# A change to a kernel

A Trainium2 kernel in Tile. Each change is traced through the code before it is run; then its result is given, and at the end why.

## The inputs

From the reference program:

~~~python
kernel_name = 'mk_hybrid_d1_jaxref_r4_0a2a10'
~~~

The reference program's inputs, by name, type and shape:

~~~text
L0_attn_a_x: float32 [4, 1024, 256]
L0_attn_a_W_in: float32 [3, 256, 256]
L0_attn_a_b_in: float32 [3, 256]
L0_attn_a_params_log: float32 [3, 256]
L0_attn_a_W_mid: float32 [2, 256, 256]
L0_attn_a_b_mid: float32 [2, 256]
L0_attn_a_w1_w: float32 [256, 256]
L0_attn_a_w1_b: float32 [256]
L0_attn_a_w2_w: float32 [256, 256]
L0_attn_a_w2_b: float32 [256]
L0_attn_a_ln_g: float32 [256]
L0_attn_a_ln_b: float32 [256]
L0_attn_b_Wq: float32 [512, 256]
L0_attn_b_Wkv_down: float32 [64, 256]
L0_attn_b_Wk_up: float32 [512, 64]
L0_attn_b_Wv_up: float32 [512, 64]
L0_attn_b_Wo: float32 [256, 512]
L0_ffn_weight: float32 [256, 256]
L0_ffn_bias: float32 [256]
L0_ffn_so_conv_w: float32 [64, 4]
L0_ffn_so_conv_b: float32 [64]
L0_ffn_so_gamma: float32 [64]
L0_ffn_so_beta: float32 [64]
L0_ffn_so_lin_w: float32 [256, 64]
L0_ffn_so_lin_b: float32 [256]
L0_ffn_si_conv_w: float32 [64, 4]
L0_ffn_si_conv_b: float32 [64]
L0_ffn_si_gamma: float32 [64]
L0_ffn_si_beta: float32 [64]
L0_ffn_si_lin_w: float32 [256, 64]
L0_ffn_si_lin_b: float32 [256]
~~~

## The kernel

This version passes the check below. Parts that the changes do not touch are left out, as marked.

~~~python
import math
from contextlib import ExitStack, nullcontext
from itertools import chain
import concourse.bass as bass
import concourse.tile as tile
from concourse import mybir
from concourse._compat import with_exitstack
from concourse.masks import make_identity
F32 = mybir.dt.float32
I32 = mybir.dt.int32
F32R = mybir.dt.float32r
BF16 = mybir.dt.bfloat16
# ... lines 13 to 17 left out
P = 128
B = 4
T = 1024
D = 256
KD = D // P
TPB = T // P
NT = B * TPB
NBLK = B * T // 512
HEADS = 8
HD = 64
PAIRS = HEADS // 2
TOPK = 32
EPS = 1e-5
V_BIN = 0
V_PAR = 6
V_BMID = 12
# ... lines 34 to 39 left out
NV = 27
# ... lines 41 to 56 left out
def exp_exact(nc, pool, x, n, tag):
    def new(s, dt=F32):
        return pool.tile([P, n], dt, tag=f"{tag}_{s}", name=f"{tag}_{s}")
    xc, k, f, q, p2, out = new("x"), new("k"), new("f"), new("q"), new("p", I32), new("o")
    nc.vector.tensor_scalar(xc, x, -87.0, 88.0, ALU.max, ALU.min)
    nc.vector.tensor_scalar(k, xc, 1.0 / math.log(2.0), 12582912.0, ALU.mult, ALU.add)
    nc.vector.tensor_scalar(k, k, 12582912.0, None, ALU.subtract)
    nc.vector.scalar_tensor_tensor(f, k, -0.693359375, xc, ALU.mult, ALU.add)
    nc.vector.scalar_tensor_tensor(f, k, 2.12194440054690583e-4, f, ALU.mult, ALU.add)
    nc.vector.tensor_scalar(q, f, 1.0 / math.factorial(7), None, ALU.mult)
    for i in range(6, 0, -1):
        nc.vector.scalar_tensor_tensor(q, q, 1.0 / math.factorial(i), f, ALU.add, ALU.mult)
    nc.vector.tensor_scalar(p2, k, 127.0, 8388608.0, ALU.add, ALU.mult)
    nc.vector.scalar_tensor_tensor(out, q, 1.0, p2.bitcast(F32), ALU.add, ALU.mult)
    return out
def cos_sin(nc, pool, theta, n):
# ... lines 73 to 75 left out
    nc.vector.tensor_scalar(k, theta, 1.0 / (2.0 * math.pi), 12582912.0, ALU.mult, ALU.add)
    nc.vector.tensor_scalar(k, k, 12582912.0, None, ALU.subtract)
# ... lines 78 to 80 left out
    nc.vector.scalar_tensor_tensor(z, k, -c1, theta, ALU.mult, ALU.add)
    nc.vector.scalar_tensor_tensor(z, k, -c2, z, ALU.mult, ALU.add)
    nc.vector.scalar_tensor_tensor(z, k, -c3, z, ALU.mult, ALU.add)
# ... lines 84 to 86 left out
    for i in (9, 7, 5, 3):
        sign = 1.0 if i % 4 == 1 else -1.0
        nc.vector.scalar_tensor_tensor(s, s, sign / math.factorial(i), z2, ALU.add, ALU.mult)
    nc.vector.scalar_tensor_tensor(s, s, 1.0, z, ALU.add, ALU.mult)
    nc.vector.tensor_scalar(c, z2, 1.0 / math.factorial(12), None, ALU.mult)
    for i in (10, 8, 6, 4, 2):
        sign = 1.0 if i % 4 == 0 else -1.0
        nc.vector.scalar_tensor_tensor(c, c, sign / math.factorial(i), z2, ALU.add, ALU.mult)
    nc.vector.tensor_scalar(c, c, 1.0, None, ALU.add)
    for _ in range(2):
        nc.vector.scalar_tensor_tensor(t, s, -2.0, s, ALU.mult, ALU.mult)
        nc.vector.scalar_tensor_tensor(s, s, 2.0, c, ALU.mult, ALU.mult)
        last = nc.vector.tensor_scalar(c, t, 1.0, None, ALU.add).ins
    return c, s, last
def layer_norm(nc, pool, tag, views, rstd=None, shift=None):
# ... lines 102 to 106 left out
    for i, v in enumerate(views):
        st = pool.tile([P, 6], F32, tag=f"{tag}_st", name=f"{tag}_st", bufs=4)
        nc.vector.bn_stats(st, v)
        nc.vector.bn_aggr(mv[:, i, :], st)
    rsqrt(nc, pool, tag, mv[:, :, 1], rstd)
    nc.vector.scalar_tensor_tensor(shift, mv[:, :, 0], -1.0, rstd, ALU.mult, ALU.mult)
    return rstd, shift
def normalized_t(nc, pool, psum, tag, ptag, views, rstd, shift, ident):
    pt = psum.tile([P, KD, len(views) * P], ptag, "pt")
    for i in range(len(views)):
        xn = pool.tile([P, D], F32, tag="fx_xn", name="xn", bufs=2)
        nc.scalar.activation(xn, views[i], AF.Identity, bias=shift[:, i : i + 1], scale=rstd[:, i : i + 1])
        for k in range(KD):
            nc.tensor.transpose(pt[:, k, i * P : (i + 1) * P], xn[:, k * P : (k + 1) * P], ident)
    return pt
def warm(nc, pool, func):
    t = pool.tile([P, 1], F32, tag="warm", name="warm")
    nc.gpsimd.memset(t, 0.0)
    nc.scalar.activation(t, t, func)
def split(nc, hi, lo, src):
    last = nc.scalar.copy(hi, src).ins
    nc.vector.tensor_tensor(lo, src, hi.bitcast(F32), ALU.subtract)
    return last
def products(nc, dst, pairs, start=True, stop=True):
# ... lines 131 to 141 stand in the diff
        nc = self.nc = tc.nc
        self.ident, self.vecs, self.brow, self.psum = ident, vecs, brow, psum
        cp = ctx.enter_context(tc.tile_pool(name="lru_c", bufs=1))
        self.sp = ctx.enter_context(tc.tile_pool(name="lru_s", bufs=2))
        self.wp = ctx.enter_context(tc.tile_pool(name="lru_w", bufs=1))
# ... lines 147 to 194 stand in the diff
                else:
# ... lines 196 to 210 stand in the diff
        rstd, shift = layer_norm(nc, self.sp, "lx", xs)
        for j in range(2):
            r = slice(2 * j, 2 * j + 2)
            pt = normalized_t(nc, self.sp, self.psum, "lx", "pt", xs[r], rstd[:, r], shift[:, r], self.ident)
            last = split(nc, *(v[:, :, j * 256 : (j + 1) * 256] for v in xnt), pt)
# ... lines 216 to 245 stand in the diff
        nc.vector.tensor_tensor(hi, ui, cc, ALU.mult)
# ... lines 247 to 268 stand in the diff
        n = len(tiles) * P
        ot, zt = bufs or self.buffers()
# ... lines 271 to 281 stand in the diff
            for k in range(KD):
                nc.tensor.matmul(
                    pz, w[:, k, 2, c * P : (c + 1) * P], ot[:, k, :], start=(k == 0), stop=(k == KD - 1)
                )
            last_gelu = nc.scalar.activation(zt[:, c, :], pz, AF.Gelu, bias=vecs[:, V_B1 + c : V_B1 + c + 1])
        self.last_gelu = last_gelu.ins
        yield
        for c in range(KD):
            pz = self.psum.tile([P, 512], tag, "pz2")[:, 0:n]
            for k in range(KD):
                nc.tensor.matmul(
                    pz, w[:, k, 3, c * P : (c + 1) * P], zt[:, k, :], start=(k == 0), stop=(k == KD - 1)
                )
            nc.vector.scalar_tensor_tensor(
                ot[:, c, :], pz, vecs[:, V_B2 + c : V_B2 + c + 1], ot[:, c, :], ALU.add, ALU.add
            )
        yield
        pys = []
        for j in range(len(tiles) // 2):
            py = self.psum.tile([P, 2, D], "pu" if tag == "pu" else "py", "py")
            for i in range(2):
                tk = slice((2 * j + i) * P, (2 * j + i + 1) * P)
                for k in range(KD):
                    nc.tensor.transpose(py[:, i, k * P : (k + 1) * P], ot[:, k, tk], self.ident)
            pys += [py[:, 0, :], py[:, 1, :]]
        rstd, shift = layer_norm(nc, sp, f"ly{len(tiles)}", pys)
        gain, base = self.brow[:, 0, :], self.brow[:, 1, :]
        for q, tile_q in enumerate(tiles):
            xt = xs[tile_q]
            yn = sp.tile([P, D], F32, tag="yn", name="yn", bufs=3)
            if last:
                nc.gpsimd.tensor_tensor(xt, xt, base, ALU.add)
            self.last_yn = nc.scalar.activation(
                yn, pys[q], AF.Identity, bias=shift[:, q : q + 1], scale=rstd[:, q : q + 1]
            ).ins
            if last:
                engine = nc.vector if bufs else nc.gpsimd
                engine.tensor_tensor(yn, yn, gain, ALU.mult)
                engine.tensor_tensor(xt, xt, yn, ALU.add)
            else:
                nc.gpsimd.tensor_tensor(yn, yn, gain, ALU.mult)
                nc.gpsimd.tensor_tensor(yn, yn, base, ALU.add)
                nc.gpsimd.tensor_tensor(xt, xt, yn, ALU.add)
        yield
class Ffn:
    def __init__(self, tag, tc, bp, x, w):
# ... lines 328 to 331 left out
        self.bst = bp.tile([P, NBLK + 1, 6], F32, tag="bst", name=f"bst_{tag}", bufs=2)
        self.counted = 0
        self.dram, self.turned, self.full = None, {}, {}
    def head(self, blk, sp, psum, ptag, pairs=(0, 1), xtag="fx", ttag="ft"):
        nc, w = self.nc, self.w
        if blk not in self.norm:
            self.norm[blk] = self.bp.tile([P, 2, 4], F32, tag=f"norm{blk}", name=f"norm{blk}_{self.tag}")
            self.xc[blk] = self.bp.tile([P, 512], F32, tag=f"xc{blk}", name=f"xc{blk}_{self.tag}")
        norm = self.norm[blk]
        tiles = slice(2 * pairs[0], 2 * pairs[-1] + 2)
        tokens = slice(256 * pairs[0], 256 * pairs[-1] + 256)
        n = 256 * len(pairs)
        layer_norm(
            nc, sp, f"fx{len(pairs)}", self.x[blk * 4 : blk * 4 + 4][tiles], norm[:, 0, tiles], norm[:, 1, tiles]
        )
        yield
        tt = sp.tile([P, KD, 512], F32, tag=ttag, name="ft", bufs=1 if ttag == "ft" else 2)[:, :, 0:n]
        for i, j in enumerate(pairs):
            r = slice(2 * j, 2 * j + 2)
            xs = self.x[blk * 4 + 2 * j : blk * 4 + 2 * j + 2]
            pt = normalized_t(nc, sp, psum, xtag, ptag, xs, norm[:, 0, r], norm[:, 1, r], w.ident)
            nc.scalar.copy(tt[:, :, i * 256 : (i + 1) * 256], pt)
            yield
        if self.dram:
            if blk not in self.turned:
                self.turned[blk] = self.dram.tile([P, KD, 512], F32, tag=f"tt{blk}", name=f"tt{blk}")
            nc.sync.dma_start(self.turned[blk][:, :, tokens], tt)
        pc = psum.tile([P, 512], ptag, "pc")[:, 0:n]
        for k in range(KD):
            nc.tensor.matmul(pc[k * 64 : (k + 1) * 64, :], w.cw[:, k, :], tt[:, k, :], start=True, stop=True)
        c = self.xc[blk][:, tokens]
        self.convolved = nc.scalar.activation(c, pc, AF.Identity, bias=w.vecs[:, V_CB : V_CB + 1]).ins
        nc.vector.bn_stats(self.bst[:, self.counted, :], c)
        self.counted += 1
        yield
# ... lines 367 to 383 left out
    def load(self, blk, sp, tag="ta"):
# ... lines 385 to 392 left out
    def ahead(self, blk, sp, psum, tag):
        nc = self.nc
        tt = self.load(blk, sp)
        self.full[blk] = self.dram.tile([P, 4, D], F32, tag=f"pf{blk}", name=f"pf{blk}")
        for j in range(2):
            pf = psum.tile([P, 2, D], tag, "pfa")
# ... lines 399 to 406 left out
        return self.nc.scalar.activation(x, x, AF.Gelu, bias=self.bt, scale=self.bs).ins
    def tile(self, i, sp, psum, tags, out=None, fast=False, parts=None, tt=None):
# ... lines 409 to 411 left out
        blk, tk = i // 4, slice((i % 4) * P, (i % 4 + 1) * P)
        full = None
        if blk in self.full:
            full = sp.tile([P, D], F32, tag="full", name="full")
            nc.sync.dma_start(full, self.full[blk][:, i % 4, :])
        pl = psum.tile([P, 2, D], tags[0], "pl")
        self.logits_product(pl, i)
# ... lines 419 to 425 left out
        for s in range(2):
            self.ordered(nc.vector.max, m8[:, s, 0, :], pl[:, s, :])
        nc.gpsimd.tensor_scalar(nm, m8[:, :, 0, 0], -1.0, 0.0, ALU.mult, ALU.add)
        for s in range(2):
            nc.scalar.activation(
                ex[:, s, :], pl[:, s, :], AF.Exp, bias=nm[:, s : s + 1], accum_out=ssum[:, s : s + 1]
            )
            self.last_exp = nc.scalar.activation(e8[:, s, :], m8[:, s, 0, :], AF.Exp, bias=nm[:, s : s + 1]).ins
# ... lines 434 to 440 left out
        pool.tensor_tensor(ex, ex, wk, ALU.subtract)
# ... lines 442 to 445 left out
        norm = self.norm[blk]
        if full is not None:
            nc.vector.scalar_tensor_tensor(full, full, rs[:, 0:1], ex[:, 0, :], ALU.mult, ALU.mult)
            ob = full
        else:
            if tt is not None:
                pf = psum.tile([P, D], tags[2], "pf")
                self.full_product(pf, tt, q)
            else:
                xn = sp.tile([P, D], F32, tag="fxn", name="fxn")
                with self.tc.issue_after(self.convolved):
                    nc.scalar.activation(
                        xn, x, AF.Identity, bias=norm[:, 1, q : q + 1], scale=norm[:, 0, q : q + 1]
                    )
                pf = self.product(sp, psum, tags, xn, None, parts)
            ob = sp.tile([P, D], F32, tag="ob", name="ob")
            nc.scalar.mul(ob, pf, rs[:, 0:1])
            pool.tensor_tensor(ob, ob, ex[:, 0, :], ALU.mult)
        yield
        xg = sp.tile([P, D], F32, tag="xg", name="xg", bufs=2)
        sc = sp.tile([P, 2], F32, tag="sc", name="sc")
        pool.tensor_scalar(sc, norm[:, :, q], rs[:, 1:2], 0.0, ALU.mult, ALU.add)
        nc.scalar.activation(xg, x, AF.Identity, bias=sc[:, 1:2], scale=sc[:, 0:1])
        pool.tensor_tensor(xg, xg, ex[:, 1, :], ALU.mult)
        nc.gpsimd.tensor_tensor(x, x, ob, ALU.add)
        pi = self.product(sp, psum, tags, xg, w.bias, parts)
        if out is None or fast:
            nc.vector.tensor_tensor(x, x, pi, ALU.add)
        else:
            yi = sp.tile([P, D], F32, tag="yi", name="yi")
# ... lines 476 to 482 stand in the diff
            ins = make(*args).ins
        self.last_topk = ins if self.keep else None
    def product(self, sp, psum, tags, v, bias, parts):
        nc, w = self.nc, self.w
        px = psum.tile([P, KD, P], tags[1], "px")
        for k in range(KD):
            nc.tensor.transpose(px[:, k, :], v[:, k * P : (k + 1) * P], w.ident)
        dst = psum.tile([P, D], tags[2], "pf")
        if bias is not None:
            nc.tensor.matmul(dst, w.ones, bias, start=True, stop=False)
        if parts:
            vt = [sp.tile([P, KD, P], F32R, tag=f"vt{i}", name=f"vt{i}", bufs=1) for i in range(2)]
            split(nc, *vt, px)
            products(
                nc,
                dst,
                [([t[:, k, :] for t in vt], [t[:, k, :] for t in parts]) for k in range(KD)],
                start=bias is None,
            )
            return dst
        vt = sp.tile([P, KD, P], F32, tag="vt", name="vt", bufs=2)
        nc.scalar.copy(vt, px)
        for k in range(KD):
            nc.tensor.matmul(
                dst, vt[:, k, :], w.wf[:, k, :], start=(k == 0 and bias is None), stop=(k == KD - 1)
            )
        return dst
def attn_weights(nc, pool, psum, tag, w_attn, w_down, wqk, wvo, wd):
# ... lines 511 to 517 left out
    def halves(parts, src):
        nc.scalar.copy(parts[0], src)
        nc.gpsimd.tensor_tensor(parts[1], src, parts[0].bitcast(F32), ALU.subtract)
    halves(wd, t)
    for k in range(KD):
        pm = psum.tile([P, 512], tag, "pmw")
        for h in range(HEADS):
            nc.tensor.matmul(
                pm[:, h * HD : (h + 1) * HD],
# ... lines 527 to 532 left out
        nc.scalar.mul(t, pm, HD**-0.5)
        halves([v[:, k, :] for v in wqk], t)
        yield
    for g in range(0, PAIRS, 2):
        pm = psum.tile([P, 2, D], tag, "pmw")
        for j in range(4):
            h = 2 * g + j
            nc.tensor.matmul(
                pm[j % 2 * HD : (j % 2 + 1) * HD, j // 2, :],
# ... lines 542 to 550 left out
QB = 256
QT = QB // P
class Attention:
    def __init__(self, tc, x, ident, ident64, wqk, wvo, wd, sp, wp):
        self.nc, self.x, self.ident, self.ident64 = tc.nc, x, ident, ident64
        self.wqk, self.wvo, self.wd, self.sp, self.wp = wqk, wvo, wd, sp, wp
        self.hp = None
        self.k, self.xnt, self.qs, self.on = {}, {}, {}, {}
    def prepare(self, b, nb, psum, tag, groups=((0, 1), (2, 3)), whole=True):
        nc, sp, wp = self.nc, self.sp, self.wp
        xs = self.x[b * TPB + 4 * nb : b * TPB + 4 * nb + 4]
        xnt = self.xnt[b, nb] = [
            wp.tile([P, KD, 512], F32R, tag=f"xnt{nb}{part}", name=f"xnt{nb}{part}") for part in range(2)
        ]
        if nb == 0:
            self.k[b] = (
                wp.tile([P, T], F32R, tag="kh", name="kh", bufs=2),
                wp.tile([P, T], F32R, tag="kl", name="kl", bufs=2),
                wp.tile([P, TPB, HD], F32, tag="la", name="la", bufs=2),
            )
        for group in groups:
# ... lines 572 to 575 left out
            sl = slice(group[0] * P, (group[-1] + 1) * P)
# ... lines 577 to 583 left out
    def latents(self, b, nb, sl, psum, tag):
        nc = self.nc
        kh, kl, _ = self.k[b]
        xnt = [t[:, :, sl] for t in self.xnt[b, nb]]
        n = sl.stop - sl.start
        to = slice(nb * 512 + sl.start, nb * 512 + sl.stop)
        pm = psum.tile([P, 512], tag, "pml")[:, 0:n]
# ... lines 591 to 593 left out
        nc, (kh, kl, la) = self.nc, self.k[b]
# ... lines 595 to 601 left out
    def queries(self, b, nb, g, psum, tag):
        nc, xnt = self.nc, self.xnt[b, nb]
        qs = self.qs[b, nb, g] = self.wp.tile([P, 2, 512], F32R, tag="qs", name="qs", bufs=2)
        pm = psum.tile([P, 512], tag, "pmq")
# ... lines 606 to 613 left out
    def heads(self, b, psum):
        nc, sp, wp = self.nc, self.sp, self.hp
        kh, kl, la = self.k[b]
        pending = []
        for nb, g, qb in ((nb, g, qb) for nb in range(2) for g in range(PAIRS) for qb in range(512 // QB)):
            if g == 0:
                self.on[b, nb, qb] = [
                    wp.tile([P, PAIRS, QB], F32R, tag=f"on{qb}{part}", name=f"on{qb}{part}") for part in range(2)
# ... lines 622 to 624 left out
            for q2 in range(QT):
                tk = slice(qb * QB + q2 * P, qb * QB + (q2 + 1) * P)
                for j in range(2):
                    sc = psum.tile([P, T], "sc", "sc")
                    for i, kk in enumerate((kh, kl)):
                        for kb in range(2):
                            sl = slice(kb * 512, (kb + 1) * 512)
# ... lines 632 to 640 left out
                    for half in range(2):
# ... lines 642 to 645 left out
                        dst = pts[j][:, 4 * half : 4 * half + 4, q2 * P : (q2 + 1) * P]
# ... lines 647 to 655 left out
    def values_sum(self, pts, on, la, psum):
        nc = self.nc
        po = psum.tile([P, QB], "s", "pmo")
# ... lines 659 to 668 left out
    def output(self, b, nb, psum, tiles=range(4)):
# ... lines 670 to 697 left out
def run(*gens):
    for g in gens:
        for _ in g:
            pass
class Weights:
    pass
def ffn_weights(nc, rp, cp, w, lint, lin_t, w_ffn, rows):
    vecs = w.vecs
    grp = cp.tile([P, 32], F32, tag="grp", name="grp")
# ... lines 707 to 713 left out
    for s in range(2):
        for k in range(KD):
            nc.gpsimd.tensor_scalar(
                w.cw[:, k, s * 32 : (s + 1) * 32],
                grp,
                vecs[:, V_CW + 2 * s + k : V_CW + 2 * s + k + 1],
                0.0,
                ALU.mult,
                ALU.add,
# ... lines 723 to 728 left out
    nc.scalar.dma_start(w.wf, w_ffn)
    nc.gpsimd.memset(w.ones, 1.0)
    parts = [slice(32 * i, 32 * i + 32) for i in range(3)]
    for dst, at in ((w.linb[:, 0:D], 0), (w.linb[:, D : 2 * D], D), (w.bias, 4 * D)):
        v = rp.tile([P, D], F32, tag="v", name="v")
        nc.gpsimd.memset(v, 0.0)
        for i in range(3):
            nc.scalar.dma_start(v[32 * i : 32 * i + 1, :], rows[0:1, at : at + D])
        nc.scalar.copy(dst, v)
        nc.gpsimd.tensor_tensor(v, v, dst, ALU.subtract)
        for i in (1, 2):
            nc.scalar.copy(dst[parts[i], :], v[parts[i], :])
        nc.gpsimd.tensor_tensor(v[parts[2], :], v[parts[2], :], dst[parts[2], :], ALU.subtract)
        nc.scalar.copy(dst[parts[2], :], v[parts[2], :])
@with_exitstack
def tile_kernel(ctx: ExitStack, tc: tile.TileContext, x_in, w_lru, vecs_in, rows, w_ffn, lin_t, w_attn, w_down, out):
    nc = tc.nc
    cp = ctx.enter_context(tc.tile_pool(name="const", bufs=1))
    xp = ctx.enter_context(tc.tile_pool(name="x", bufs=1))
    bp = ctx.enter_context(tc.tile_pool(name="ffn_b", bufs=1))
    vecs = cp.tile([P, NV], F32, tag="vecs", name="vecs")
    nc.scalar.dma_start(vecs, vecs_in)
# ... lines 751 to 758 stand in the diff
    nc.scalar.copy(ident64, ident[0:HD, 0:HD])
    w = Weights()
    w.ident, w.vecs = ident, vecs
    w.wf = cp.tile([P, KD, D], F32, tag="wf", name="wf")
    lint = cp.tile([P, 2, D], F32, tag="lint", name="lint")
    w.lint = lint.rearrange("p a b -> p (a b)")
    w.ones = cp.tile([P, P], BF16, tag="ones", name="ones")
    w.linb = cp.tile([P, 2 * D], BF16, tag="linb", name="linb")
    w.bias = cp.tile([P, D], BF16, tag="bias", name="bias")
    w.cw = cp.tile([P, KD, 64], F32, tag="cw", name="cw")
    f1 = Ffn("f1", tc, bp, x, w)
    f1.dram = ctx.enter_context(tc.tile_pool(name="dram", bufs=1, space=DRAM))
    f2 = Ffn("f2", tc, bp, x, w)
    with ExitStack() as c1:
        psum = Banks(c1.enter_context(tc.tile_pool(name="ps1", space=PSUM)), {"pu": 2, "po": 2, "py": 2, "pt": 2})
        brow = c1.enter_context(tc.tile_pool(name="brow", bufs=1)).tile([P, 2, D], F32, tag="brow", name="brow")
# ... lines 775 to 796 stand in the diff
                    ffn_weights(
# ... lines 798 to 808 stand in the diff
            run(f1.head(blk, lru.sp, psum, "pt"))
# ... lines 810 to 816 stand in the diff
            next(halves[i])
        with tc.issue_after(lru.last_gelu):
            run(f1.head(NBLK - 3, lru.sp, psum, "pt"))
        with tc.issue_after(lru.last_yn):
            run(f1.head(NBLK - 2, lru.sp, psum, "pt"))
        run(*(f1.head(NBLK - 1, lru.sp, psum, "pu", (i,), "lx", "zt") for i in range(2)))
    with ExitStack() as c2:
        sp = c2.enter_context(tc.tile_pool(name="at_s", bufs=2))
        wp = c2.enter_context(tc.tile_pool(name="at_w", bufs=1))
        two = lambda shape, name: [wp.tile(shape, F32R, tag=f"{name}{i}", name=f"{name}{i}") for i in range(2)]
        wqk, wvo, wd = two([P, KD, HEADS * HD], "wqk"), two([P, PAIRS, D], "wvo"), two([P, KD, P], "wd")
        wfs = two([P, KD, D], "wf")
        nc.scalar.copy(wfs[0], w.wf)
        nc.gpsimd.tensor_tensor(wfs[1], w.wf, wfs[0].bitcast(F32), ALU.subtract)
        at = Attention(tc, x, ident, ident64, wqk, wvo, wd, sp, wp)
        with ExitStack() as c4:
            psum = Banks(
                c4.enter_context(tc.tile_pool(name="ps4", space=PSUM)), {"pl": 2, "px": 1, "pf": 2, "at": 3}
            )
            fp = c4.enter_context(tc.tile_pool(name="f_t", bufs=4))
            weights = attn_weights(nc, fp, psum, "at", w_attn, w_down, wqk, wvo, wd)
            f1.norm_scale(sp)
            tts = [f1.load(blk, fp, f"tt{blk}") for blk in range(2)]
            f1.gelu(0)
            with tc.issue_after(f1.gelu(1)):
                for blk in range(2, NBLK):
                    g = f1.gelu(blk)
            with tc.issue_after(g):
                warm(nc, sp, AF.Exp)
            tiles = [
                f1.tile(i, fp, psum, ("pl", "px", "pf"), fast=i == TPB - 1, tt=tts[i // 4]) for i in range(TPB)
            ]
            aheads = chain(*(f1.ahead(blk, fp, psum, "pf") for blk in range(2, NBLK)))
            first = at.prepare(0, 0, psum, "at")
            second = at.prepare(0, 1, psum, "at", ((0, 1), (2,), (3,)), False)
            queries = at.queries(0, 0, 0, psum, "at")
            places = {4: [first] * 2, 5: [first] * 3 + [at.values(0, 0, psum, "at")], 7: [queries] + [second] * 4}
            f1.keep = True
            next(tiles[0])
            logits = f1.last_logits
            for i in range(TPB + 1):
                if i + 1 < TPB:
                    next(tiles[i + 1])
                if i < TPB:
                    next(tiles[i])
                    next(tiles[i])
                    with tc.issue_after(logits):
                        next(weights, None)
                if i:
                    run(tiles[i - 1])
# ... lines 867 to 870 left out
            run(second)
            f1.keep, f1.last_topk = False, None
        psum = Banks(c2.enter_context(tc.tile_pool(name="ps2", space=PSUM)), {"sc": 2, "t": 2, "s": 2})
        at.hp = c2.enter_context(tc.tile_pool(name="at_h", bufs=1))
        fp = c2.enter_context(tc.tile_pool(name="f_s", bufs=2))
        for b in range(B):
            side = [
                (nb * 32 + 8 * g - 7, at.queries(b, nb, g, psum, "s"), 1)
                for nb in range(2)
                for g in range(PAIRS)
                if nb or g
            ]
            side.append((33, at.output(b, 0, psum), 1))
            side.append((40, f2.head(2 * b, sp, psum, "s"), 2))
            if b:
                side.append((2, at.output(b - 1, 1, psum), 1))
                side.append((8, f2.head(2 * b - 1, sp, psum, "s"), 2))
            if b == 0:
                side.append((1, at.values(0, 1, psum, "s"), 1))
            if b == B - 1:
                side.append((63, at.output(b, 1, psum, range(2)), 1))
                side.append((64, f2.head(NBLK - 1, sp, psum, "s", (0,)), 1))
            if b < B - 1:
                side += [(12 + 4 * i, f1.tile((b + 1) * TPB + i, fp, psum, "sss", parts=wfs), [0, 2, 8, 1]) for i in range(TPB)]
                side.append((38, chain(at.prepare(b + 1, 0, psum, "s"), at.values(b + 1, 0, psum, "s")), 1.5))
                side.append((55, at.queries(b + 1, 0, 0, psum, "s"), 1))
                side.append((52, chain(at.prepare(b + 1, 1, psum, "s"), at.values(b + 1, 1, psum, "s")), 1.5))
            merge(at.heads(b, psum), side)
        run(at.output(B - 1, 1, psum, range(2, 4)), f2.head(NBLK - 1, sp, psum, "s", (1,)))
    with ExitStack() as c3:
        psum = Banks(c3.enter_context(tc.tile_pool(name="ps3", space=PSUM)), {"pl": 2, "px": 3, "pf": 3})
        fp = c3.enter_context(tc.tile_pool(name="f_e", bufs=4))
        f2.norm_scale(fp)
        with tc.issue_after(f2.convolved):
# ... lines 905 to 911 stand in the diff
                next(tiles[i + 1])
            if i == 0:
                logits = f2.last_logits
            if i < NT:
                next(tiles[i])
                with tc.issue_after(logits):
                    next(tiles[i])
            if i:
                run(tiles[i - 1])
            if i == 1:
                with tc.issue_after(f2.last_exp):
                    for blk in range(1, NBLK):
                        f2.gelu(blk)
def kernel(**inputs):
    import numpy as np
    import concourse.bacc as bacc
    from concourse.bass_utils import run_bass_kernel_spmd
    a = {k: np.asarray(v) for k, v in inputs.items()}
    la, lb, lf = "L0_attn_a_", "L0_attn_b_", "L0_ffn_"
    def chunks(v):
        return v.reshape(-1, P).T
    vecs = np.concatenate(
        [
            chunks(a[la + "b_in"]),
            chunks(a[la + "params_log"]),
            chunks(a[la + "b_mid"]),
            chunks(a[la + "w1_b"]),
            chunks(a[la + "w2_b"]),
        ]
        + [
            np.stack([a[lf + "so_" + n], a[lf + "si_" + n]]).reshape(2, KD, 32).transpose(1, 0, 2).reshape(P, 1)
            for n in ("conv_b", "gamma", "beta")
        ]
        + [chunks(a[lf + "so_conv_w"].reshape(D)), chunks(a[lf + "si_conv_w"].reshape(D))],
        axis=1,
    )
    rows = np.concatenate(
        [
            a[lf + "so_lin_b"],
            a[lf + "si_lin_b"],
            a[la + "ln_g"],
            a[la + "ln_b"],
            a[lf + "bias"],
# ... lines 955 to 963 stand in the diff
        return v.reshape(HEADS, HD, -1).transpose(1, 0, 2)
    w_attn = np.concatenate(
        [
            np.concatenate([heads(a[lb + "Wq"]), heads(a[lb + "Wk_up"])], axis=2),
            np.concatenate([heads(a[lb + "Wo"].T), heads(a[lb + "Wv_up"])], axis=2),
        ],
        axis=0,
    )
    wdt = a[lb + "Wkv_down"].T.reshape(KD, P, HD).transpose(1, 0, 2)
    w_down = np.concatenate([wdt, wdt], axis=2)
    arrays = {
        "in_x": a[la + "x"].reshape(B * T, D),
        "in_w_lru": w_lru,
        "in_vecs": vecs,
        "in_rows": rows,
        "in_w_ffn": w_ffn,
        "in_lin_t": lin_t,
        "in_w_attn": w_attn,
        "in_w_down": w_down,
    }
    arrays = {k: np.ascontiguousarray(v) for k, v in arrays.items()}
    nc = bacc.Bacc("TRN2", target_bir_lowering=False, num_devices=1)
    args = [nc.dram_tensor(k, v.shape, F32, kind="ExternalInput").ap() for k, v in arrays.items()]
    args.append(nc.dram_tensor("out_0", (B * T, D), F32, kind="ExternalOutput").ap())
# ... lines 988 to 990 left out
    return r.results[0]["out_0"].reshape(B, T, D)
~~~

## The check

Each version is built for the chip and then run in the instruction-level simulator with its race detector on. The run must end, and the outputs must be finite and agree with the reference within bounds. A version can fail by a data race, a semaphore race, a deadlock, NaN or inf, wrong values, a read of memory that it has not written, or a refusal by the build. The simulator fills memory that was never written with NaN and refuses most reads of bytes that still belong to an earlier tile. Tile gives a tile its slot at its first write; tiles of one tag take their slots in the order in which the code first writes them, while other ready work may be reordered; a deadlock over slots is found when the kernel is built.

## Change 1, to the kernel above

~~~diff
--- before.py
+++ after.py
@@ -131,11 +131,17 @@
     terms = [(x, y) for a, b in pairs for x, y in ((a[0], b[0]), (a[0], b[1]), (a[1], b[0]))]
     for i, (x, y) in enumerate(terms):
         nc.tensor.matmul(dst, x, y, start=start and i == 0, stop=stop and i == len(terms) - 1)
+def by_block(v):
+    return [
+        v[b * T : (b + 1) * T, :].rearrange("(q p r) d -> r p q d", p=P, r=CH)[r] for b in range(B) for r in range(CH)
+    ]
 class Banks:
     def __init__(self, pool, bufs):
         self.pool, self.bufs = pool, bufs
     def tile(self, shape, tag, name):
         return self.pool.tile(shape, F32, tag=tag, name=name, bufs=self.bufs[tag])
+CH = 2
+TC = T // CH
 class Lru:
     def __init__(self, tc, ctx, ident, vecs, brow, w_lru, psum):
         self.tc = tc
@@ -147,48 +153,56 @@
         self.cp = cp
         self.evacuated, self.scanned, self.xnt_first = [], [], None
         w = self.w = cp.tile([P, KD, 4, D], F32, tag="w", name="w_lru")
-        self.w_in = []
+        wt = self.wt = cp.tile([P, KD, 2, D], F32, tag="wt", name="wt")
+        self.w_o = cp.tile([P, KD, D], F32, tag="w_o", name="w_o")
+        self.w_in, self.w_mid = {0: [], 1: []}, {1: [[w[:, k, e, :] for e in range(2)] for k in range(KD)]}
         for e in range(3):
-            stage = self.sp.tile([P, KD, D], F32, tag="ot", name="stage")
+            stage = self.w_o if e == 2 else self.sp.tile([P, KD, D], F32, tag="ot", name="stage")
             nc.scalar.dma_start(stage, w_lru[:, :, e])
-            parts = [cp.tile([P, KD, D], F32R, tag=f"w{e}{i}", name=f"w{e}{i}") for i in range(2)]
+            parts = self.two(f"w{e}")
             nc.scalar.copy(parts[0], stage)
             nc.gpsimd.tensor_tensor(parts[1], stage, parts[0].bitcast(F32), ALU.subtract)
-            self.w_in.append(parts)
+            self.w_in[1].append(parts)
+            if e == 1:
+                nc.scalar.dma_start(wt, w_lru[:, :, 7:9])
         for e in (slice(3, 5), slice(5, 7)):
             nc.scalar.dma_start(w[:, :, e.start - 3 : e.stop - 3], w_lru[:, :, e])
-    def tables(self):
+    def two(self, name):
+        return [self.cp.tile([P, KD, D], F32R, tag=f"{name}{i}", name=f"{name}{i}") for i in range(2)]
+    def tables(self, between):
         nc, cp, vecs = self.nc, self.cp, self.vecs
         par = exp_exact(nc, cp, vecs[:, V_PAR : V_PAR + 6], 6, "par")
         nc.scalar.mul(self.w[:, :, 1, :], self.w[:, :, 1, :], -1.0)
-        levels = T.bit_length() - 1
+        levels = TC.bit_length()
         ang = cp.tile([P, levels, KD], F32, tag="ang", name="ang")
         powers = cp.tile([P, levels, KD], F32, tag="powers", name="powers")
         for l in range(levels):
             nc.gpsimd.memset(powers[:, l, :], float(2**l))
         nc.vector.tensor_tensor(ang, powers, par[:, None, 2:4].to_broadcast([P, levels, KD]), ALU.mult)
         cn, sn, self.turns = cos_sin(nc, cp, ang.rearrange("p l c -> p (l c)"), levels * KD)
+        nnu = cp.tile([P, KD], F32, tag="nnu", name="nnu")
+        nc.vector.tensor_scalar(nnu, par[:, 0:2], -1.0, None, ALU.mult)
+        rad = exp_exact(nc, cp, nnu, KD, "rad")
+        lam = cp.tile([P, 2, KD], F32, tag="lam", name="lam")
+        for i, v in enumerate((cn, sn)):
+            nc.vector.tensor_tensor(lam[:, i, :], rad, v[:, 0:KD], ALU.mult)
+        self.rad = cp.tile([P, KD], F32, tag="rad2", name="rad2")
+        nc.vector.tensor_tensor(self.rad, rad, rad, ALU.mult)
         self.gam = par[:, 4:6]
-        gb = self.gb = cp.tile([P, 2, KD], F32, tag="gb", name="gb")
-        for e in range(2):
-            nc.vector.tensor_tensor(gb[:, e, :], self.gam, vecs[:, V_BIN + 2 * e : V_BIN + 2 * e + 2], ALU.mult)
-        ob = self.ob = cp.tile([P, KD], F32, tag="ob", name="ob")
-        nc.vector.tensor_tensor(ob, vecs[:, V_BIN + 4 : V_BIN + 6], vecs[:, V_BMID : V_BMID + 2], ALU.add)
-        nc.vector.tensor_tensor(ob, ob, vecs[:, V_BMID + 2 : V_BMID + 4], ALU.subtract)
-        self.ends = cp.tile([P, 2, KD], F32, tag="ends", name="ends")
-        ct = self.ct = cp.tile([P, KD, T], F32, tag="ct", name="ct")
-        st = self.st = cp.tile([P, KD, T], F32, tag="st", name="st")
+        self.first_weights(lam)
+        between()
+        ct = self.ct = cp.tile([P, KD, TC], F32, tag="ct", name="ct")
+        st = self.st = cp.tile([P, KD, TC], F32, tag="st", name="st")
         nc.gpsimd.memset(ct[:, :, 0:1], 1.0)
         nc.gpsimd.memset(st[:, :, 0:1], 0.0)
-        self.doubled = []
-        for l in range(levels):
+        for l in range(levels - 1):
             n = 2**l
             for c in range(KD):
                 t1 = self.wp.tile([P, 512], F32, tag="u0", name="t1", bufs=4)
                 t2 = self.wp.tile([P, 512], F32, tag="u1", name="t2", bufs=4)
                 c0, s0 = ct[:, c, 0:n], st[:, c, 0:n]
                 c1, s1 = ct[:, c, n : 2 * n], st[:, c, n : 2 * n]
-                ca, sa = (v[:, l * KD + c : l * KD + c + 1] for v in (cn, sn))
+                ca, sa = (v[:, (l + 1) * KD + c : (l + 1) * KD + c + 1] for v in (cn, sn))
                 if c == 0:
                     nc.vector.tensor_scalar(t1[:, 0:n], s0, sa, None, ALU.mult)
                     nc.vector.tensor_scalar(t2[:, 0:n], c0, sa, None, ALU.mult)
@@ -196,15 +210,78 @@
                     nc.scalar.mul(t1[:, 0:n], s0, sa)
                     nc.scalar.mul(t2[:, 0:n], c0, sa)
                 nc.vector.scalar_tensor_tensor(c1, c0, ca, t1[:, 0:n], ALU.mult, ALU.subtract)
-                self.tabled = nc.vector.scalar_tensor_tensor(s1, s0, ca, t2[:, 0:n], ALU.mult, ALU.add).ins
-                self.doubled.append(self.tabled)
-        with self.tc.issue_after(self.tabled):
-            self.radii(par)
-    def radii(self, par):
-        nc, cp = self.nc, self.cp
-        nnu = cp.tile([P, KD], F32, tag="nnu", name="nnu")
-        nc.vector.tensor_scalar(nnu, par[:, 0:2], -1.0, None, ALU.mult)
-        self.rad = exp_exact(nc, cp, nnu, KD, "rad")
+                nc.vector.scalar_tensor_tensor(s1, s0, ca, t2[:, 0:n], ALU.mult, ALU.add)
+    def first_weights(self, lam):
+        nc, cp, vecs, wt = self.nc, self.cp, self.vecs, self.wt
+        self.turn = [[lam[:, i, k : k + 1] for i in range(2)] for k in range(KD)]
+        tw = [self.sp.tile([P, KD, D], F32, tag="zt", name=f"tw{e}") for e in range(2)]
+        for k in range(KD):
+            self.turned(tw[0][:, k, :], wt[:, k, 0, :], wt[:, k, 1, :], k, -1)
+            self.turned(tw[1][:, k, :], wt[:, k, 1, :], wt[:, k, 0, :], k, 1)
+        for e in range(2):
+            pw = self.psum.tile([P, KD, D], "po", "pw")
+            for i in range(KD):
+                for k in range(KD):
+                    nc.tensor.transpose(
+                        pw[:, i, k * P : (k + 1) * P], tw[e][:, k, i * P : (i + 1) * P], self.ident
+                    )
+            parts = self.two(f"f{e}")
+            split(nc, *parts, pw)
+            self.w_in[0].append(parts)
+        gf = cp.tile([P, 2, KD], F32, tag="gf", name="gf")
+        gb = self.gb = cp.tile([P, 2, KD], F32, tag="gb", name="gb")
+        t = cp.tile([P, 2, KD], F32, tag="gt", name="gt")
+        for e in range(2):
+            nc.gpsimd.tensor_tensor(gf[:, e, :], self.gam, vecs[:, V_BIN + 2 * e : V_BIN + 2 * e + 2], ALU.mult)
+        for e in range(2):
+            nc.gpsimd.tensor_tensor(gb[:, e, :], gf[:, e, :], lam[:, 0, :], ALU.mult)
+            nc.gpsimd.tensor_tensor(t[:, e, :], gf[:, 1 - e, :], lam[:, 1, :], ALU.mult)
+            nc.gpsimd.tensor_tensor(gb[:, e, :], gb[:, e, :], t[:, e, :], ALU.add if e else ALU.subtract)
+            nc.gpsimd.tensor_tensor(gb[:, e, :], gb[:, e, :], gf[:, e, :], ALU.add)
+        self.gf = gf
+    def output_weights(self):
+        nc, cp, vecs, w, wt = self.nc, self.cp, self.vecs, self.w, self.wt
+        gw = [self.sp.tile([P, KD, D], F32, tag="zt", name=f"gw{e}") for e in range(2)]
+        for e in range(2):
+            for k in range(KD):
+                nc.scalar.mul(gw[e][:, k, :], w[:, k, e, :], self.gam[:, k : k + 1])
+        pm = self.psum.tile([P, KD, D], "po", "pm")
+        for i in range(KD):
+            ri = slice(i * P, (i + 1) * P)
+            nc.tensor.matmul(pm[:, i, :], self.ident, self.w_o[:, i, :], start=True, stop=False)
+            for k in range(KD):
+                for e in range(2):
+                    nc.tensor.matmul(
+                        pm[:, i, :], wt[:, k, e, ri], gw[e][:, k, :], start=False, stop=(k == KD - 1 and e == 1)
+                    )
+        parts = self.two("f2")
+        split(nc, *parts, pm)
+        self.w_in[0].append(parts)
+        wm = cp.tile([P, KD, 2, D], F32, tag="wm", name="wm")
+        for k in range(KD):
+            self.turned(wm[:, k, 0, :], w[:, k, 0, :], w[:, k, 1, :], k, 1)
+            self.turned(wm[:, k, 1, :], w[:, k, 1, :], w[:, k, 0, :], k, -1)
+        self.w_mid[0] = [[wm[:, k, e, :] for e in range(2)] for k in range(KD)]
+        ob = self.ob = cp.tile([P, CH, KD], F32, tag="ob", name="ob")
+        nc.gpsimd.tensor_tensor(ob[:, 1, :], vecs[:, V_BIN + 4 : V_BIN + 6], vecs[:, V_BMID : V_BMID + 2], ALU.add)
+        nc.gpsimd.tensor_tensor(ob[:, 1, :], ob[:, 1, :], vecs[:, V_BMID + 2 : V_BMID + 4], ALU.subtract)
+        pb = self.psum.tile([P, KD], "po", "pb")
+        for c in range(KD):
+            terms = [(k, e) for k in range(KD) for e in range(2)]
+            for i, (k, e) in enumerate(terms):
+                nc.tensor.matmul(
+                    pb[:, c : c + 1],
+                    w[:, k, e, c * P : (c + 1) * P],
+                    self.gf[:, e, k : k + 1],
+                    start=(i == 0),
+                    stop=(i == len(terms) - 1),
+                )
+        nc.vector.tensor_tensor(ob[:, 0, :], ob[:, 1, :], pb, ALU.add)
+    def turned(self, dst, a, b, k, sign):
+        nc = self.nc
+        t = self.sp.tile([P, D], F32, tag="yn", name="turned", bufs=3)
+        nc.scalar.mul(t, b, self.turn[k][1])
+        nc.vector.scalar_tensor_tensor(dst, a, self.turn[k][0], t, ALU.mult, ALU.add if sign > 0 else ALU.subtract)
     def head(self, xs):
         nc = self.nc
         xnt = [self.wp.tile([P, KD, 512], F32R, tag=f"xnt{i}", name=f"xnt{i}", bufs=4) for i in range(2)]
@@ -216,30 +293,34 @@
             if self.xnt_first is None:
                 self.xnt_first = last
         return xnt
-    def inputs(self, dst, e, c, xnt, tokens, stop=True):
+    def inputs(self, dst, r, e, c, xnt, tokens, start=True, stop=True):
         co = slice(c * P, (c + 1) * P)
         products(
             self.nc,
             dst,
-            [([t[:, k, co] for t in self.w_in[e]], [t[:, k, tokens] for t in xnt]) for k in range(KD)],
+            [([t[:, k, co] for t in self.w_in[r][e]], [t[:, k, tokens] for t in xnt]) for k in range(KD)],
+            start=start,
             stop=stop,
         )
-    def states(self, xnt, nb, c, first=False):
+    def states(self, xnts, c, first=False):
         nc, wp = self.nc, self.wp
         u = []
         for e in range(2):
-            pu = self.psum.tile([P, 512], "pu", "pu")
-            self.inputs(pu, e, c, xnt, slice(0, 512))
-            ue = wp.tile([P, 512], F32, tag=f"u{e}", name=f"u{e}", bufs=4)
+            pu = self.psum.tile([P, TC], "pu", "pu")
+            for r in (1, 0):
+                self.inputs(pu, r, e, c, xnts[r], slice(0, TC), start=r == 1, stop=r == 0)
+            ue = wp.tile([P, TC], F32, tag=f"u{e}", name=f"u{e}", bufs=4)
             last = nc.scalar.activation(
                 ue, pu, AF.Identity, bias=self.gb[:, e, c : c + 1], scale=self.gam[:, c : c + 1]
             )
             self.evacuated.append(last.ins)
             u.append(ue)
         ur, ui = u
-        tokens = slice(nb * 512, (nb + 1) * 512)
-        cc, ss = self.ct[:, c, tokens], self.st[:, c, tokens]
-        hr, hi = h = [wp.tile([P, 512], F32, tag=f"h{e}{c}", name=f"h{e}{c}", bufs=3) for e in range(2)]
+        cc, ss = self.ct[:, c, :], self.st[:, c, :]
+        full = [wp.tile([P, TC + 1], F32, tag=f"h{e}{c}", name=f"h{e}{c}", bufs=2) for e in range(2)]
+        for v in full:
+            nc.gpsimd.memset(v[:, 0:1], 0.0)
+        hr, hi = h = [v[:, 1 : TC + 1] for v in full]
         other = nc.vector if first else nc.gpsimd
         nc.vector.tensor_tensor(hr, ur, cc, ALU.mult)
         other.tensor_tensor(ur, ur, ss, ALU.mult)
@@ -247,22 +328,19 @@
         nc.gpsimd.tensor_tensor(ui, ui, ss, ALU.mult)
         nc.vector.tensor_tensor(hr, hr, ui, ALU.add)
         nc.vector.tensor_tensor(hi, hi, ur, ALU.subtract)
-        rb = self.rad[:, c : c + 1].to_broadcast([P, 512])
-        ends = [self.ends[:, e, c : c + 1] for e in range(2)]
-        for e in range(2):
-            nc.vector.tensor_tensor_scan(h[e], rb, h[e], ends[e] if nb else 0.0, ALU.mult, ALU.add)
-            if nb == 0:
-                nc.scalar.copy(ends[e], h[e][:, 511:512])
+        rb = self.rad[:, c : c + 1].to_broadcast([P, TC])
+        for v in h:
+            nc.vector.tensor_tensor_scan(v, rb, v, 0.0, ALU.mult, ALU.add)
         nc.gpsimd.tensor_tensor(ur, hr, ss, ALU.mult)
         other.tensor_tensor(ui, hi, ss, ALU.mult)
         nc.vector.tensor_tensor(hr, hr, cc, ALU.mult)
         nc.vector.tensor_tensor(hi, hi, cc, ALU.mult)
         nc.vector.tensor_tensor(hr, hr, ui, ALU.subtract)
         self.scanned.append(nc.vector.tensor_tensor(hi, hi, ur, ALU.add).ins)
-        return h
+        return full
     def buffers(self):
         return [self.sp.tile([P, KD, 512], F32, tag=t, name=t, bufs=n) for t, n in (("ot", 2), ("zt", 2))]
-    def outputs(self, xs, xnt, h, pairs, last, tag="po", bufs=None):
+    def outputs(self, r, xs, xnt, h, pairs, last, tag="po", bufs=None):
         nc, w, sp, vecs = self.nc, self.w, self.sp, self.vecs
         tiles = range(2 * pairs[0], 2 * pairs[-1] + 2)
         sl = slice(tiles[0] * P, (tiles[-1] + 1) * P)
@@ -271,11 +349,13 @@
         for c in range(KD):
             co = slice(c * P, (c + 1) * P)
             po = self.psum.tile([P, 512], tag, "po")[:, 0:n]
-            self.inputs(po, 2, c, xnt, sl, stop=False)
-            terms = [(w[:, k, e, co], h[k][e][:, sl]) for k in range(KD) for e in range(2)]
-            for i, (lt, r) in enumerate(terms):
-                nc.tensor.matmul(po, lt, r, start=False, stop=(i == len(terms) - 1))
-            nc.scalar.activation(ot[:, c, :], po, AF.Identity, bias=self.ob[:, c : c + 1])
+            self.inputs(po, r, 2, c, xnt, sl, stop=False)
+            terms = [
+                (self.w_mid[r][k][e][:, co], h[k][e][:, sl.start + r : sl.stop + r]) for k in range(KD) for e in range(2)
+            ]
+            for i, (lt, v) in enumerate(terms):
+                nc.tensor.matmul(po, lt, v, start=False, stop=(i == len(terms) - 1))
+            nc.scalar.activation(ot[:, c, :], po, AF.Identity, bias=self.ob[:, r, c : c + 1])
             yield
         for c in range(KD):
             pz = self.psum.tile([P, 512], "pu", "pz")[:, 0:n]
@@ -476,7 +556,7 @@
             nc.scalar.copy(yi, pi)
             nc.gpsimd.tensor_tensor(x, x, yi, ALU.add)
         if out is not None:
-            nc.sync.dma_start(out[i * P : (i + 1) * P, :], x)
+            nc.sync.dma_start(out[i // 4][:, i % 4, :], x)
         yield
     def ordered(self, make, *args):
         with self.tc.issue_after(self.last_topk) if self.last_topk else nullcontext():
@@ -751,8 +831,9 @@
     blocks = [xp.tile([P, 4, D], F32, tag=f"x{blk}", name=f"x{blk}") for blk in range(NBLK)]
     x = [t[:, q, :] for t in blocks for q in range(4)]
     def load_x(engine, blk):
-        engine.dma_start(blocks[blk], x_in[blk * 512 : (blk + 1) * 512, :].rearrange("(q p) d -> p q d", p=P))
+        engine.dma_start(blocks[blk], by_block(x_in)[blk])
     load_x(nc.sync, 0)
+    load_x(nc.sync, 1)
     ident = cp.tile([P, P], F32, tag="ident", name="ident")
     make_identity(nc, ident)
     ident64 = cp.tile([HD, HD], F32R, tag="ident64", name="ident64")
@@ -775,22 +856,20 @@
         lru = Lru(tc, c1, ident, vecs, brow, w_lru, psum)
         xb = [x[4 * k : 4 * k + 4] for k in range(NBLK)]
         xnt = [lru.head(xb[0])]
-        load_x(nc.sync, 1)
-        lru.tables()
+        lru.tables(lambda: xnt.append(lru.head(xb[1])))
         with tc.issue_after(lru.xnt_first):
             for blk in range(2, 4):
                 load_x(nc.scalar, blk)
-        h = [[lru.states(xnt[0], 0, c, first=c == 0) for c in range(KD)]]
-        with tc.issue_after(lru.doubled[18]):
-            xnt.append(lru.head(xb[1]))
+        h = [[lru.states(xnt, c, first=c == 0) for c in range(KD)]]
+        lru.output_weights()
         with tc.issue_after(lru.evacuated[3]):
             nc.scalar.dma_start(brow.rearrange("p a b -> p (a b)"), rows[0, 2 * D : 4 * D].partition_broadcast(P))
         with tc.issue_after(lru.scanned[0]):
-            xnt.append(lru.head(xb[2]))
-        h.append([lru.states(xnt[1], 1, c) for c in range(KD)])
+            xnt += [lru.head(xb[k]) for k in (2, 3)]
+        h.append([lru.states(xnt[2:4], c) for c in range(KD)])
         for k in range(NBLK):
             last = k >= NBLK - 2
-            if k == 1:
+            if k == 0:
                 with tc.issue_after(lru.evacuated[7]):
                     for blk in range(4, NBLK):
                         load_x(nc.scalar, blk)
@@ -798,11 +877,11 @@
                         nc, c1.enter_context(tc.tile_pool(name="rows", bufs=1)), cp, w, lint, lin_t, w_ffn, rows
                     )
             if k < NBLK - 1:
-                run(lru.outputs(xb[k], xnt[k], h[k], (0, 1), last))
-            if k + 2 < NBLK:
-                h.append([lru.states(xnt[k + 2], (k + 2) % 2, c) for c in range(KD)])
-            if 2 < k + 3 < NBLK:
-                xnt.append(lru.head(xb[k + 3]))
+                run(lru.outputs(k % CH, xb[k], xnt[k], h[k // CH], (0, 1), last))
+            if k + 4 < NBLK:
+                xnt.append(lru.head(xb[k + 4]))
+                if k % CH:
+                    h.append([lru.states(xnt[k + 3 : k + 5], c) for c in range(KD)])
             if 2 <= k < NBLK - 2:
                 run(f1.head(k - 2, lru.sp, psum, "pt"))
         for blk in range(4, NBLK - 3):
@@ -810,7 +889,7 @@
         k = NBLK - 1
         ot, zt = lru.buffers()
         halves = [
-            lru.outputs(xb[k], xnt[k], h[k], (i,), last, tag, [v[:, :, c : c + 256] for v in (ot, zt)])
+            lru.outputs(k % CH, xb[k], xnt[k], h[k // CH], (i,), last, tag, [v[:, :, c : c + 256] for v in (ot, zt)])
             for i, tag, c in ((0, "pu", 0), (1, "po", 256))
         ]
         for i in (0, 0, 1, 0, 1, 0, 1, 0, 1, 1):
@@ -905,7 +984,7 @@
             warm(nc, fp, AF.Gelu)
         with tc.issue_after(f2.gelu(0)):
             warm(nc, fp, AF.Exp)
-        tiles = [f2.tile(i, fp, psum, ("pl", "px", "pf"), out, fast=i >= NT - 2) for i in range(NT)]
+        tiles = [f2.tile(i, fp, psum, ("pl", "px", "pf"), by_block(out), fast=i >= NT - 2) for i in range(NT)]
         next(tiles[0])
         for i in range(NT + 1):
             if i + 1 < NT:
@@ -955,9 +1034,16 @@
         ]
     )[None]
     w_lru = np.concatenate(
-        [a[la + "W_in"], a[la + "W_mid"], a[la + "w1_w"][None], a[la + "w2_w"][None]], axis=0
+        [
+            a[la + "W_in"],
+            a[la + "W_mid"],
+            a[la + "w1_w"][None],
+            a[la + "w2_w"][None],
+            a[la + "W_in"][0:2].transpose(0, 2, 1),
+        ],
+        axis=0,
     )
-    w_lru = w_lru.reshape(7, KD, P, D).transpose(2, 1, 0, 3)
+    w_lru = w_lru.reshape(9, KD, P, D).transpose(2, 1, 0, 3)
     w_ffn = a[lf + "weight"].reshape(KD, P, D).transpose(1, 0, 2)
     lin_t = np.stack([a[lf + "so_lin_w"].T, a[lf + "si_lin_w"].T])
     def heads(v):
~~~

### Trace

1. Hunks in order.
- `by_block`, `CH`, `TC`: new DRAM views, 2 chunks, 512 steps.
- `__init__`: `wt`, `w_o`, `w_in` and `w_mid` as dicts.
- `tables`: 10 angle levels, `lam`, `rad2`, half-length `ct`/`st`.
- `first_weights`, `output_weights`, `turned`: new, using tags "zt", "yn", PSUM "po", and `f00..f21`, `wm`, `gf`, `gb`, `gt`, `ob`.
- `states`: two `xnt` blocks per call; h tiles [P, 513], bufs 2.
- `outputs`: argument `r`, shifted h slice.
- `Ffn.tile`, `load_x`: addressing through `by_block`.
- Main loop: `xnt` and `h` scheduling, load at `k == 0`.
- Host: `w_lru` grows to 9 slabs.

2. Addressing. `"(q p r) d -> r p q d"` with p=128, r=2 on 1024 rows gives q=4. Block 2b+r holds tokens b·1024+256q+2p+r as [128, 4, 256], the shape of `blocks[blk]`. The store uses `out[i // 4][:, i % 4, :]`: tile 5 goes to block 1, q=1, the same tokens. The printed attention and FFN lines treat a batch as a set of tokens; the masked-out lines of `heads` are not shown. `prepare` still reads eight tiles of one batch, so no batch mixing arises.

3. Recurrence algebra. For odd tokens h' = λ²h + λu_even + u_odd. `rad2` is rad². Table level l doubles with `cn[(l + 1) * KD + c]`, so index m has angle 2mθ. `TC.bit_length()` is 10, the loop runs l=0..8, and l+1 peaks at 9, inside the table. The columns reach 2·256=512, the full length.

4. Turned input weights. `wt` slab e holds W_in[e] transposed with the state on partitions, so per-partition λ applies. tw0 = W0·λr − W1·λi and tw1 = W1·λr + W0·λi, which are the real and imaginary parts. The transpose of `tw[e][:, k, i*P:]` into `pw[:, i, k*P:]` restores input on partitions. The host layout `reshape(9, KD, P, D).transpose(2, 1, 0, 3)` matches `w_lru[:, :, 7:9]`. The bias: gb0 = gf0·λr − gf1·λi + gf0; gb1 = gf1·λr + gf0·λi + gf1. Correct for the pair.

5. Even-token outputs. w[..,1] is already negated in `tables`, before `output_weights`. Coefficient of the previous real state: Cr·λr − Ci·λi = w0·λr + w1·λi, sign 1. Of the imaginary: −Cr·λi − Ci·λr = w1·λr − w0·λi, sign −1. Both match `wm`. `pm` = W_o + ΣW_in[e]·γ·w_e by way of `wt[:, k, e, ri]`, whose transpose is W_in[e] rows ri. `ob[:, 0]` adds Σw·gf. Slice `sl.start + r` reads column m (the state before) for r=0 and m+1 for r=1; column 0 is zeroed by `nc.gpsimd.memset(v[:, 0:1], 0.0)`, and columns 1..512 are written by the rotation. Every column read has a writer.

6. Do accumulation groups sharing a bank clear one another? In `pm`, group i=0 takes 1+4 matmuls and ends before i=1 starts. The start flag clears has_written bits and not data, as the Trainium skill's PSUM page says, and group 0 adds nothing afterwards. `pb` columns likewise run in turn. In `states`, r=1 starts and r=0 continues with `start=r == 1, stop=r == 0`; `products` applies start only at i == 0. One group per bank.

7. Slots of `xnt` (4 per tag). Initial list is blocks 0–3. At k=0 outputs of block 0 come first, then head(4) takes slot 0; its readers `states` h[0] and outputs 0 precede it. k=1: head(5) after outputs 1, then `xnt[4:6]`. k=3: `xnt[6:8]`, length 8 reached. k=4 onward adds none. h (2 per tag): h[2] at k=1 follows outputs 0 and 1, the only readers of h[0]; h[3] at k=3 follows outputs 2 and 3. The tail uses h[7//2]=h[3]. No wait cycle forms.

8. Other tags. "zt" holds tw0, tw1, then gw0, gw1, then output buffers and, in the last two `f1.head` calls, their `tt`, two slots; the transposes and matmuls reading each pair are written before the next pair. "yn" has three slots, each scratch used at once. "po" tiles pw, pw, pm, pb are each evacuated before outputs. The PSUM tag counts stay 2+2+2+2=8 banks.

9. Python references. `evacuated[7]` is read at k=0; h[0] and h[1] each append four, so index 7 exists. `scanned[0]` and `evacuated[3]` exist after h[0]. Removed `doubled`, `tabled`, `ends` have no printed reader. `w_in[0][2]` is appended in `output_weights`, before the first `outputs` runs. The old loop variable `r` became `v`, so `r` survives for the `ob` index.

10. Operand rules. GpSimd works only on gf, gb, t, ob, h and vecs in SBUF; `pb`, `pw`, `pm` are read by ACT and VectorE. The h view starts 4 bytes in, and the Trainium skill's SBUF page requires only element alignment, which fp32 meets.

11. Is there SBUF room? Visible bytes per partition in the c1 phase: const 7,424; x 32,768; ffn_b about 17,100; lru_c: w 8,192, wt 4,096, w_o 2,048, w parts 12,288, f parts 12,288, wm 4,096, ct+st 8,192 and small tables about 2,000, making 53,200; lru_s: ot 8,192, zt 8,192, yn 3,072, fx_xn 2,048, ft 4,096, statistics about 2,000, making 27,600; lru_w: xnt 32,768, u 16,384, h 8·2,080=16,640, making 65,792; brow 2,048; rows 1,024. The sum is about 206,960, against about 212,800. Growth over the passing code is +22,528 − 8,192 − 7,936 ≈ 6,400. About 6,000 bytes remain, and some small tiles are in left-out lines, so this is tight. The printed lines show it fitting.

12. Forecast. No printed line breaks ordering, shape or algebra. The riskiest new access is the shifted h read for r=0, closed by the column-0 memset and by Tile's tracked dependencies. The remaining doubt is the space total and unseen tag names in `cos_sin`. The version is expected to pass.

Verdict before the run: it passes the check (chance of passing: 77 in 100).

### Result

The version passed the check. It also gave the right result on a Trainium2 chip.

## Why change 1 passed

A near version read memory that it had not written, or went out of bounds:

~~~text
RuntimeError: Attempt to read data for sbuf tensor x4_70 (id: 11) accessed memory that's uninitialized
~~~

From that version to this one:

~~~diff
--- before.py
+++ after.py
@@ -870,5 +870,5 @@
         for k in range(NBLK):
             last = k >= NBLK - 2
-            if k == 1:
+            if k == 0:
                 with tc.issue_after(lru.evacuated[7]):
                     for blk in range(4, NBLK):
~~~

The easiest place to break was the order of the late loads and the first read of block 4. In the main loop, trip `k = 0` now reaches `if k + 4 < NBLK:` and runs `xnt.append(lru.head(xb[k + 4]))`, so it reads `xb[4]`, the tiles of `x4`. Their writer is `load_x(nc.scalar, blk)` for `blk in range(4, NBLK)`. Because the guard is `if k == 0:` and stands above the append in the same trip, that load is written before the read, and Tile can order the read after it.

In the near version the guard is `if k == 1:`, the only line that differs. There trip 0 reads `x4` one trip before any code writes it, so no dependency exists to wait on. Its message, "sbuf tensor x4_70 ... accessed memory that's uninitialized", names that tensor.

The kernel before the change used the same `if k == 1:` safely. It appended `lru.head(xb[k + 3])`, so block 3 was read at trip 0 and block 4 first at trip 1, below the load.

The earlier trip does not leave the load's anchor undefined: `h[0]` and `h[1]` append four entries each, so `lru.evacuated[7]` exists. The deciding rule, that a read must follow its writer in the code, comes from the code and the message.

The trace in hindsight. The forecast was right, but its reasons left out the main risk. Step 7 noted that head(4) runs at `k = 0` and checked only the slot of `xnt`; step 1 listed "load at `k == 0`" without asking who writes `x4` first. Step 9 closed only the existence of `evacuated[7]`.

Step 2 is loose in "`prepare` still reads eight tiles of one batch": its slice holds four tiles per call, and the two calls for a batch make the eight. Step 10 is false in "GpSimd works only on gf, gb, t, ob, h and vecs": it also touches `ur`, `ui`, `ss`, `lam`, `self.gam` and the weight stages, all in SBUF.

The space sum in step 11 recounts to about 206,960 bytes. The result settles the space doubt and the unseen tags in `cos_sin`. Step 2 rested partly on left-out lines of `heads`.

To carry over. When a software-pipelined loop reads further ahead (here from `k + 3` to `k + 4`), check for the first trip that each newly reached block's load is written earlier in the code than its read.
